# A change to a kernel

A Trainium2 kernel in raw Bass. Each change is traced through the code before it is run; then its result is given, and at the end why.

## The inputs

From the reference program:

~~~python
kernel_name = 'mk_seq_preln_d2_jaxref_r8_327f8a'
~~~

The reference program's inputs, by name, type and shape:

~~~text
L0_attn_h: float32 [4, 1024, 128]
L0_attn_W0: float32 [128, 384]
L0_attn_W1: float32 [128, 384]
L0_ffn_router_w: float32 [128, 8]
L0_ffn_router_b: float32 [8]
L0_ffn_W1: float32 [8, 128, 512]
L0_ffn_b1: float32 [8, 512]
L0_ffn_W2: float32 [8, 512, 128]
L0_ffn_b2: float32 [8, 128]
L1_attn_rms1_w: float32 [128]
L1_attn_rms2_w: float32 [128]
L1_attn_in_proj_w: float32 [512, 128]
L1_attn_conv_w: float32 [256, 4]
L1_attn_conv_b: float32 [256]
L1_attn_x_proj_w: float32 [40, 256]
L1_attn_dt_proj_w: float32 [256, 8]
L1_attn_dt_proj_b: float32 [256]
L1_attn_A_log: float32 [256, 16]
L1_attn_D_skip: float32 [256]
L1_attn_out_proj_w: float32 [128, 256]
L1_attn_fc1_w: float32 [256, 128]
L1_attn_fc1_b: float32 [256]
L1_attn_fc2_w: float32 [256, 256]
L1_attn_fc2_b: float32 [256]
L1_attn_fc3_w: float32 [128, 256]
L1_attn_fc3_b: float32 [128]
L1_ffn_wqkv: float32 [2, 128, 1536]
L1_ffn_q_scale: float32 [2, 64]
L1_ffn_k_scale: float32 [2, 64]
L1_ffn_wo: float32 [2, 512, 128]
L1_ffn_ln_g: float32 [2, 128]
L1_ffn_ln_b: float32 [2, 128]
L1_ffn_w1: float32 [2, 128, 682]
L1_ffn_b1: float32 [2, 682]
L1_ffn_w2: float32 [2, 341, 128]
L1_ffn_b2: float32 [2, 128]
~~~

## The kernel

This version passes the check below. Parts that the changes do not touch are left out, as marked.

~~~python
from collections import namedtuple
from contextlib import ExitStack
import numpy as np
import concourse.bass as bass
from concourse import mybir
F32 = mybir.dt.float32
BF16 = mybir.dt.bfloat16
U32 = mybir.dt.uint32
ACT = mybir.ActivationFunctionType
ALU = mybir.AluOpType
AX_X = mybir.AxisListType.X
P = 128
SEQS = 4
T = 1024
CH = 512
CHUNKS = T // CH
ALL = SEQS * T
EPS_LN = 1e-5
EPS_RMS = 1e-6
PRIME = 2
def done(t):
    return t + 1 + PRIME
def freed(t):
    return t - 1 + PRIME
def cols(t, width=CH):
    return bass.ds(t * width, width)
# ... lines 27 to 42 left out
        (loaded,) = semaphores(ctx, nc, "init", "loaded")
# ... lines 44 to 51 left out
def layer_norm(nc, mem, name, source, into, shifted=False, rms_into=None, loads=(), arriving=None):
    centre, mean = mem["centre"], mem["mean"]
    AHEAD = 4
# ... lines 55 to 58 left out
    with ExitStack() as ctx:
        def sb(what, shape):
            return ctx.enter_context(nc.sbuf_tensor(f"{name}_{what}", shape, F32))
        kinds = 1 if rms_into is None else 2
        square = sb("square", [P, AHEAD, CH])
        log = sb("log", [P, AHEAD, kinds, CH])
        rstd = sb("rstd", [P, AHEAD, kinds, CH])
        hs = sb("shifted", [P, SEQS, 1 + T]) if shifted else None
        bank = [ctx.enter_context(nc.psum_tensor(f"{name}_bank{n}", [P, CH], F32)) for n in range(8)]
        loaded, moved, centred, squared, variance, logged, rooted, through = semaphores(
            ctx, nc, name, "loaded moved centred squared variance logged rooted through")
# ... lines 70 to 109 left out
        def _(act):
# ... lines 111 to 113 left out
            for b in range(0, ALL // (AHEAD * CH)):
                for m in range(AHEAD + 1):
# ... lines 116 to 119 left out
                    if m >= 1:
# ... lines 121 to 123 left out
                        if kinds == 2:
                            last = nc.scalar.activation(log[:, m - 1, 1], bank[AHEAD + m - 1][:], ACT.Ln,
                                                        scale=1.0 + EPS_RMS, bias=EPS_RMS * EPS_LN)
# ... lines 127 to 153 left out
def returned_rows(mem, t):
    return mem["branch"][:, t * CH:(t + 1) * CH].rearrange("p (j d) -> p j d", d=P)
def return_and_norm(nc, mem, name, source, into, rms_into, loads):
    centre, mean, ident = mem["centre"], mem["mean"], mem["ident"]
    returned = mem["returned"]
    RING = 4
    CHUNKS_IN = ALL // CH
    with ExitStack() as ctx:
        def sb(what, shape):
            return ctx.enter_context(nc.sbuf_tensor(f"{name}_{what}", shape, F32))
        square = sb("square", [P, RING, CH])
        log = sb("log", [P, RING, 2, CH])
        rstd = sb("rstd", [P, RING, 2, CH])
        bank = [ctx.enter_context(nc.psum_tensor(f"{name}_bank{n}", [P, CH], F32)) for n in range(8)]
        loaded, back, added, centred, squared, variance, logged, rooted, through = semaphores(
# ... lines 169 to 173 left out
        def _(sp):
            for to, of in loads:
                sp.dma_start(to, of).then_inc(loaded, 16)
            sp.wait_ge(loaded, 16 * len(loads))
        @block.tensor
        def _(pe):
            for i in range(CHUNKS_IN + 2):
                t = lagging(i, 0)
                if t is not None:
# ... lines 183 to 191 stand in the diff
                    pe.wait_ge(added, t + 1)
                    if t >= RING:
                        pe.wait_ge(through, t - RING + 1)
                    nc.tensor.matmul(bank[t % RING][:], centre[:], source[:, cols(t)], start=True, stop=True
                                     ).then_inc(centred, 1)
                t = lagging(i, 2)
                if t is not None:
                    pe.wait_ge(squared, t + 1)
# ... lines 200 to 202 left out
        def _(act):
            act.preload_act_table_set("natural_log_exp_and_others")
            for i in range(CHUNKS_IN + 1):
# ... lines 206 to 212 left out
                if t is not None:
                    act.wait_ge(variance, t + 1)
                    nc.scalar.activation(log[:, t % RING, 0], bank[RING + t % RING][:], ACT.Ln, bias=EPS_LN)
                    nc.scalar.activation(log[:, t % RING, 1], bank[RING + t % RING][:], ACT.Ln,
                                         scale=1.0 + EPS_RMS, bias=EPS_RMS * EPS_LN).then_inc(logged, 1)
# ... lines 218 to 238 left out
def min_gru(ctx, nc, mem, dram):
    x = mem["x"]
    LAYERS = ((0, 0), (1, 2))
    def sb(name, shape, dt=F32):
        return ctx.enter_context(nc.sbuf_tensor(f"gru_{name}", shape, dt))
# ... lines 244 to 248 left out
    cand, update, keep, gate, value, scan, mix = (
        sb(name, [P, 2, 2, CH]) for name in "cand update keep gate value scan mix".split())
    bank = [[ctx.enter_context(nc.psum_tensor(f"gru_bank{layer}{g}", [P, CH], F32)) for g in range(3)]
            for layer in range(2)]
    names = "gates cand update gate keep low fed value scan off gated h".split()
    s = {name: semaphores(ctx, nc, "gru", f"{name}_0 {name}_1") for name in names}
    (x_done,) = semaphores(ctx, nc, "gru", "x_done")
# ... lines 256 to 276 left out
    def scalar_program(between, behind):
        prime(act, "cand update gate keep")
        def step(b, k, live):
            for layer, lag in LAYERS:
                if live(lag):
                    t = b * 2 + k - lag
                    act.wait_ge(s["gates"][layer], done(t))
                    act.wait_ge(s["h"][layer], freed(t))
                    for to, name, g, scale in ((cand, "cand", 0, 1.0), (update, "update", 1, 1.0),
                                               (gate, "gate", 1, -1.0), (keep, "keep", 2, 1.0)):
                        nc.scalar.activation(to[:, layer, k], bank[layer][g][:], ACT.Sigmoid, scale=scale
                                             ).then_inc(s[name][layer], 1)
                if layer == 0:
# ... lines 290 to 296 stand in the diff
            if live(3):
                t = b * 2 + k - 3
# ... lines 299 to 304 stand in the diff
                    pool.wait_ge(s["scan"][layer], done(t))
                    if layer == 0:
                        pool.wait_ge(s["h"][0], freed(t))
                    else:
                        pool.wait_ge(x_done, freed(t))
                    nc.gpsimd.tensor_tensor(mix[:, layer, k], scan[:, layer, k], h[layer][:, cols(t)],
                                            ALU.subtract).then_inc(s["off"][layer], 1)
            behind(b * 2 + k)
        steps(pool, step, CHUNKS, 3)
    def vector_program(between, behind):
        prime(dve, "low fed value scan gated h")
        def step(b, k, live):
# ... lines 317 to 332 left out
            for layer, t in mixed:
                dve.wait_ge(s["gated"][layer], done(t))
                to = h[1][:, cols(t)] if layer == 0 else mix[:, 1, 1 - k]
# ... lines 336 to 358 left out
MOE = ("cleared_tile cleared centred squared variance varied rooted logits scaled biased best "
       "same preferred first chosen turned rows "
       "ranked placed carried earlier own_slot slots blocks ends expert_no clipped "
       "block_expert edges shift shifted start fills filled_to filled "
       "scattered spare owned emptied loaded0 loaded1 columns_turned columns picked up act down out stored0 stored1")
E = 8
PARTS = 4
TOKEN_TILES = ALL // P
# ... lines 367 to 376 stand in the diff
ROW = P + 1
REGION = ALL + P
SPARE_BLOCKS = BLOCKS - TOKEN_TILES
def gru_and_experts(nc, mem, dram):
    with ExitStack() as ctx:
        def sb(name, shape):
            return ctx.enter_context(nc.sbuf_tensor(f"moe_{name}", shape, F32))
        w = {"w1": sb("w1", [P, E, PARTS * P]), "w2": sb("w2", [P, E, PARTS * P]), "b1": sb("b1", [P, E, PARTS]),
             "b2": sb("b2", [P, E, P]), "router": sb("router", [P, E]), "router_b": sb("router_b", [P, E]),
             "order": sb("order", [P, E]), "before": sb("before", [P, P]), "ones": sb("ones", [P, P]),
             "index": sb("index", [P, BLOCKS]), "numbers": sb("numbers", [P, TOKEN_TILES + 1]),
             "edge": sb("edge", [P, E, TOKEN_TILES])}
# ... lines 389 to 400 left out
def experts(ctx, nc, mem, dram, w, loads, gru):
    x, mean, ident, centre = mem["x"], mem["mean"], mem["ident"], mem["centre"]
    LAST_CHUNK = 2 * SEQS - 1
    def sb(name, shape, dt=F32):
        return ctx.enter_context(nc.sbuf_tensor(f"moe_{name}", shape, dt))
    w1, w2, b1, b2, router, router_b, order, before, ones, index, numbers, edge = (w[name] for name in (
# ... lines 407 to 426 stand in the diff
    ends = sb("ends", [1, E])
    passed = sb("passed", [1, BLOCKS, E])
    expert_no = sb("expert_no", [1, BLOCKS])
    block_expert = sb("block_expert", [1, BLOCKS], U32)
    skipped = sb("skipped", [1, BLOCKS])
    block_start = sb("block_start", [1, BLOCKS], U32)
    fill_start = sb("fill_start", [1, E], U32)
    slot_rows = gru.scan[:].rearrange("p l k c -> p (l k c)")[:, 0:2 * GROUP * ROW].rearrange(
# ... lines 435 to 439 left out
    b2_now = gru.keep[:, 1].rearrange("p k (j n) -> p (k j) n", n=P)
    hidden = gru.update[:, 1].rearrange("p k (c n) -> p k c n", n=P)
    out_rows = gru.gate[:, 1].rearrange("p k (j n) -> p k j n", n=P)
    to_experts = nc.dram_tensor("moe_to_experts", (E * REGION + SPARE_BLOCKS * P, ROW), F32, kind="Internal").ap()
# ... lines 444 to 470 stand in the diff
            sp.dma_start(to, of).then_inc(small if n < SMALL else later, 16)
        sp.wait_ge(s["cleared_tile"], 1)
        for n in range(SPARE_BLOCKS // GROUP):
            at = E * REGION + n * GROUP * P
            sp.dma_start(to_experts[at:at + GROUP * P].rearrange("(j p) d -> p j d", p=P), empty[:]
                         ).then_inc(s["cleared"], 16)
# ... lines 477 to 483 stand in the diff
        sp.wait_ge(s["filled"], 16 * E)
        sp.wait_ge(s["start"], 1)
        sp.wait_ge(s["scattered"], 16 * TOKEN_TILES)
        for n in range(2 * PAIRS):
# ... lines 488 to 544 stand in the diff
                turn(ending(r), 1)
            if opening(r) is not None:
                for k in range(PAIR):
                    centring(opening(r), k)
# ... lines 549 to 557 stand in the diff
        pe.wait_ge(s["rows"], LAST_CHUNK + 1)
        pe.wait_ge(s["fills"], 1)
        pe.wait_ge(later, 16 * (len(loads) - SMALL))
        for b in range(0, PAIRS):
            for g in range(2):
                n = b * 2 + g
                pe.wait_ge(loaded[g], (b + 1) * 16 * GROUP)
                pe.wait_ge(s["columns"], freed(n))
# ... lines 566 to 568 left out
            for m in range(2 * GROUP + 1):
                if m < 2 * GROUP:
# ... lines 571 to 575 left out
                    pe.wait_ge(s["act"], freed(i))
# ... lines 577 to 581 left out
                if m >= 1:
                    i = b * 2 * GROUP + m - 1
                    g, j = divmod(m - 1, GROUP)
                    if j == 0:
# ... lines 586 to 591 stand in the diff
                                                start=c == 0, stop=c == PARTS - 1)
                    last.then_inc(s["down"], 1)
    @block.scalar
    def _(act):
# ... lines 596 to 631 stand in the diff
                for k in range(PAIR):
# ... lines 633 to 643 stand in the diff
                nc.scalar.activation(columns[:, g], bank[g][:], ACT.Copy).then_inc(s["columns"], 1)
            for m in range(2 * GROUP):
                i = b * 2 * GROUP + m
                act.wait_ge(s["up"], done(i))
                act.wait_ge(s["down"], freed(i))
                for c in range(PARTS):
                    last = nc.scalar.activation(hidden[:, m % 2, c], bank[2 + m % 2][:, c * P:(c + 1) * P],
                                                ACT.Gelu, bias=b1_now[:, m % 4, c:c + 1])
                last.then_inc(s["act"], 1)
# ... lines 653 to 680 stand in the diff
                pool.wait_ge(stored[(g - 1) % 2], 16 * GROUP * ((g - 1) // 2 + 1))
                pool.sem_inc(s["emptied"], 1)
    @block.vector
    def _(dve):
# ... lines 685 to 744 stand in the diff
            if ending(r) is not None:
                place(ending(r))
# ... lines 747 to 756 stand in the diff
        dve.wait_ge(s["fills"], 1)
        nc.vector.tensor_reduce(blocks[:], further[:], AX_X, ALU.add).then_inc(s["blocks"], 1)
        dve.wait_ge(s["blocks"], 1)
        nc.vector.tensor_tensor_scan(ends[:], ones[0:1, 0:E], blocks[:], 0.0, ALU.mult, ALU.add
# ... lines 761 to 802 left out
        def result(b, g):
            dve.wait_ge(s["emptied"], freed(b * 2 + g))
            dve.wait_ge(s["down"], done(b * 2 * GROUP + g * GROUP + GROUP - 1))
            nc.vector.tensor_tensor(out_rows[:, g], bank[4 + g][:].rearrange("p (j d) -> p j d", j=GROUP),
                                    b2_now[:, g * GROUP:(g + 1) * GROUP], ALU.add).then_inc(s["out"], 1)
        BEHIND = 2
        for m in range(2 * GROUP):
            pick(0, m)
            if m == GROUP + BEHIND - 1:
                result(0, 0)
        for b in range(1, PAIRS):
            for m in range(2 * GROUP):
                pick(b, m)
                if m == GROUP + BEHIND - 1:
# ... lines 817 to 823 stand in the diff
        "weights fc3 fc1_folded squared power logged rstd normed up hidden0 half hidden1 down x "
        "centred spread_squared variance spread_logged rooted ready operands")
STATES = 16
CHUNK_STEPS = STATES
ALL_STEPS = 2 * SEQS * STATES
POST = STATES + 4
LAST_STEP = POST + (2 * SEQS - 1) * STATES + 16
APART = (2, 5, 8, 11, 15)
OPENS, EVERY = ALL_STEPS, 3
AHEAD, BEHIND = 2, 4
# ... lines 834 to 841 left out
def home(ctx, nc):
    return {name: ctx.enter_context(nc.sbuf_tensor(f"home_{name}", [P, 2, ALL], F32)) for name in ("dt", "u", "z")}
def mamba_and_attention(nc, mem, dram):
    ident, branch = mem["ident"], mem["branch"]
    x, mean, centre = mem["x"], mem["mean"], mem["centre"]
    RING = 4
    B_RING = 3
    C0, DA0, Y0, W0, W1 = 1, 2, 4, 6, 7
    with ExitStack() as ctx:
        ring = ExitStack()
        def kept(name, shape):
            return ctx.enter_context(nc.sbuf_tensor(f"ssm_{name}", shape, F32))
        def sb(name, shape, dt=F32):
            return ring.enter_context(nc.sbuf_tensor(f"ssm_{name}", shape, dt))
# ... lines 856 to 865 left out
        unit = sb("unit", [64, 1])
# ... lines 867 to 879 left out
        parts = sb("parts", [P, ALL], BF16)
# ... lines 881 to 890 left out
        low = b_all[0:64, 1:3]
# ... lines 892 to 894 left out
        pair = [ring.enter_context(nc.psum_tensor(f"ssm_bank{n}", [P, 2, CH], F32)) for n in range(4)]
        bank = [pair[n // 2][:, n % 2] for n in range(8)]
        s = dict(zip(SSM.split(), semaphores(ctx, nc, "ssm", SSM)))
        r = dict(zip(SCAN.split(), semaphores(ctx, nc, "scan", SCAN)))
        b_stored = semaphores(ctx, nc, "ssm", "b_stored0 b_stored1")
# ... lines 900 to 915 left out
        def _(sp):
# ... lines 917 to 924 left out
            FROM = POST + (SEQS - 1) * STATES + 24
            for i in range(ALL_STEPS + 2):
# ... lines 927 to 949 left out
                if FROM <= i < FROM + len(loads):
                    to, of = loads[i - FROM]
# ... lines 952 to 963 left out
        def _(pe):
            for name in "uz dbc dtraw".split():
                pe.sem_inc(s[name], PRIME)
            pe.wait_ge(s["folded"], 1)
            for b in range(0, SEQS):
                for k in range(2):
                    t = b * 2 + k
                    pe.wait_ge(s["z"], freed(t))
                    for m in range(4):
# ... lines 973 to 983 stand in the diff
                                                start=half == 0, stop=half == 1)
                    last.then_inc(s["dbc"], 1)
                for k in range(2):
# ... lines 987 to 992 stand in the diff
                    last.then_inc(s["dtraw"], 1)
            pe.wait_ge(s["parts"], done(2 * SEQS - 1))
            pe.wait_ge(s["dt"], done(2 * SEQS - 1))
# ... lines 996 to 1080 left out
        def _(act):
            for name in "raw tap z u low hi size small dtlog".split():
                act.sem_inc(s[name], PRIME)
            for n in b_stored:
                act.sem_inc(n, 16)
            act.preload_act_table_set("natural_log_exp_and_others")
# ... lines 1087 to 1092 stand in the diff
                    act.wait_ge(s["uz"], done(t))
                    act.wait_ge(s["conv"], freed(t))
                    act.wait_ge(s["raw"], freed(t + 1))
                    if k == 1:
                        nc.scalar.activation(raw[1][:, :, 0:3], raw[0][:, :, CH:CH + 3], ACT.Copy)
# ... lines 1098 to 1100 left out
                    act.wait_ge(s["u"], freed(t))
                    for half in range(2):
                        last = nc.scalar.activation(conv[:, k, half], bank[4 * k + half][:], ACT.Identity,
                                                    scale=conv_w[:, half, 3:4], bias=conv_b[:, half:half + 1])
                    last.then_inc(s["tap"], 1)
# ... lines 1106 to 1111 stand in the diff
                    for half in range(2):
                        last = nc.scalar.activation(u[:, half, cols(t - 1)], conv[:, 1 - k, half], ACT.Silu)
                    last.then_inc(s["u"], 1)
# ... lines 1115 to 1127 stand in the diff
                    act.wait_ge(s["dt"], freed(t))
                    nc.scalar.activation(size[:, k], pair[1 + k][:], ACT.Abs).then_inc(s["size"], 1)
                    act.wait_ge(s["size"], done(t))
                    nc.scalar.activation(size[:, k], size[:, k], ACT.Exp, scale=-1.0).then_inc(s["small"], 1)
                    act.wait_ge(s["small"], done(t))
                    nc.scalar.activation(size[:, k], size[:, k], ACT.Ln, bias=1.0).then_inc(s["dtlog"], 1)
            act.wait_ge(s["decay_ready"], 1)
            act.wait_ge(s["dt"], done(2 * SEQS - 1))
            act.wait_ge(s["dtraw"], done(2 * SEQS - 1))
            def log_and_root(t, of, to, logged, rooted):
                at = chunk_of(dt[:, 1], t)
# ... lines 1139 to 1142 left out
            for i in range(LAST_STEP + 1):
                if real(i - 2):
                    t, n = divmod(i - 2, STATES)
                    for half in range(2):
                        if real(i - 3):
                            act.wait_ge(r[f"state{half}"], up_to(i - 3))
                        nc.scalar.activation(bank[DA0 + half][:], chunk_of(dt[:, half], t), ACT.Exp,
                                             scale=decay[:, half, n:n + 1]).then_inc(r[f"da{half}"], 1)
# ... lines 1151 to 1272 left out
                    nc.vector.tensor_scalar(parts[96:128, cols(t)], rest[96:128, k], 1.0, None, ALU.mult).then_inc(s["parts"], 1)
# ... lines 1274 to 1351 left out
    def sb(name, shape, dt=F32):
        return ctx.enter_context(nc.sbuf_tensor(f"ffn_{name}", shape, dt))
# ... lines 1354 to 1388 left out
    for c, (first, size) in enumerate(HID_PARTS):
# ... lines 1390 to 1393 left out
        for to, of in ((0, 32), (32, 0)):
# ... lines 1395 to 1404 left out
    x, branch, ident, centre, mean = (mem[name] for name in ("x", "branch", "ident", "centre", "mean"))
    def sb(name, shape, dt=F32):
        return ctx.enter_context(nc.sbuf_tensor(f"at_{name}", shape, dt))
    wqkv, wo, turn, scales, w1, w2, ln_g, ln_b, b1, b2 = (mem[name] for name in (
        "wqkv", "wo", "turn", "scales", "w1", "w2", "ln_g", "ln_b", "b1", "b2"))
    qk, square, prob, qT, pT, oT, hidden, normed = (mem[name] for name in (
        "qk", "square", "prob", "qT", "pT", "oT", "hidden", "normed"))
# ... lines 1412 to 1427 left out
    power = sb("power", [P, CH])
    ln = sb("ln", [P, CH])
    rstd = sb("rstd", [P, CH])
# ... lines 1431 to 1437 left out
    sp, pe, act, pool, dve = nc.sync, nc.tensor, nc.scalar, nc.gpsimd, nc.vector
# ... lines 1439 to 1443 left out
        c, phase = divmod(g - FIRST - step, PER_CHUNK)
# ... lines 1445 to 1459 left out
        for to, name in ((eye16, "eye16"), (mask, "mask")):
# ... lines 1461 to 1517 left out
    def centring(c):
        pe.wait_ge(s["hs2"], up_to(c, 32))
        pe.wait_ge(s["attended"], up_to(c))
        nc.tensor.matmul(glu[WO_BANK][:], centre[:], sequence(hs2, c), start=True, stop=True
                         ).then_inc(s["centred"], 1)
# ... lines 1523 to 1529 left out
        first, size = HID_PARTS[p]
# ... lines 1531 to 1692 left out
        for p, (first, size) in enumerate(HID_PARTS):
# ... lines 1694 to 1841 left out
        to = chunk_of(branch, c) if c < LAYER_CHUNKS else chunk_of(x, c)
# ... lines 1843 to 1925 left out
        mem = {name: ctx.enter_context(nc.sbuf_tensor(name, shape, F32)) for name, shape in (
            ("x", [P, ALL]), ("branch", [P, ALL]), ("centre", [P, P]), ("mean", [P, P]), ("ident", [P, P]))}
# ... lines 1928 to 1938 left out
    mean = np.full((P, P), 1.0 / P, np.float32)
    pick = np.zeros((P, 32, P), np.float32)
    for first in (0, 64, 96):
# ... lines 1942 to 1946 left out
    first = masked | ((np.arange(TILE)[:, None] < WINDOW) & (np.arange(TILE)[None, :] >= WINDOW))
# ... lines 1948 to 1953 left out
    scale = base[None, :] ** ((t - T // 2) / np.float32(WINDOW // 2))[:, None]
    turn = np.zeros((2, T, 2, HEAD), np.float32)
# ... lines 1956 to 1958 left out
    turn = turn.reshape(2, TILES, P, 2, HEAD).transpose(2, 0, 1, 3, 4)
    bf16 = mybir.dt.np(BF16)
    order = np.arange(E, 0, -1, dtype=np.float32)[None, :]
    numbers = (np.arange(TOKEN_TILES + 1)[None, :] * P + np.arange(P)[:, None]).astype(np.float32)
    index = np.arange(BLOCKS, dtype=np.float32)[None, :]
    edge = (np.arange(E)[:, None] * REGION + np.arange(TOKEN_TILES)[None, :] * P).astype(np.float32)
# ... lines 1965 to 1969 left out
    dbc = np.zeros((2 * P, P), x_proj.dtype)
    dbc[:, 32:40] = x_proj[:, 0:8]
    for first in (0, 64, 96):
# ... lines 1973 to 2023 left out
    result = run_bass_kernel_spmd(nc, [arrays], core_ids=[0]).results[0]["out_x"]
    return np.ascontiguousarray(np.asarray(result).T).reshape(SEQS, T, P)
~~~

## The check

Each version is built for the chip and then run in the instruction-level simulator with its race detector on. The run must end, and the outputs must be finite and agree with the reference within bounds. A version can fail by a data race, a semaphore race, a deadlock, NaN or inf, wrong values, a read of memory that it has not written, or a refusal by the build. The simulator fills memory that was never written with NaN and refuses most reads of bytes that still belong to an earlier tile. The race detector takes semaphore waits and drains, with what follows from them, as order. Queue order serves between TensorE's matmuls and transposes, except in the row-tile case below; on another engine it does not order a compute instruction's write after an earlier compute instruction's read, whatever the distance. It also counts as data races, when nothing orders them, two engines on one PSUM bank and 32-partition quadrant, reads included; two matmuls from different row tiles of one tiling mode into one bank and quadrant; and two Pool instructions in which different Q7 cores both read or both write the same 16 partitions, the cores being counted from each operand's start partition. A wait on an engine's compute instruction covers its earlier compute instructions. Most reads of SBUF or PSUM bytes last written under another tensor's name are refused, padding included.

## Change 1, to the kernel above

~~~diff
--- before.py
+++ after.py
@@ -183,9 +183,9 @@
                     pe.wait_ge(returned[t], 16)
                     if t >= RING:
                         pe.wait_ge(logged, t - RING + 1)
+                    to = bank[RING + t % RING][:].rearrange("q (p j) -> q j p", j=CH // P)
                     for j in range(CH // P):
-                        last = nc.tensor.transpose(bank[RING + t % RING][:, j * P:(j + 1) * P], returned_rows(mem, t)[:, j],
-                                                   ident[:])
+                        last = nc.tensor.transpose(to[:, j], returned_rows(mem, t)[:, j], ident[:])
                     last.then_inc(back, 1)
                 t = lagging(i, 1)
                 if t is not None:
@@ -290,7 +290,7 @@
                     between(b * 2 + k)
             behind(b * 2 + k)
         steps(act, step, CHUNKS, 3)
-    def gpsimd_program(behind):
+    def gpsimd_program(between, behind):
         prime(pool, "off")
         pool.sem_inc(x_done, PRIME)
         def step(b, k, live):
@@ -299,6 +299,7 @@
                 pool.wait_ge(s["h"][1], done(t))
                 nc.gpsimd.tensor_tensor(x[:, cols(t)], x[:, cols(t)], mix[:, 1, 1 - k], ALU.add
                                         ).then_inc(x_done, 1)
+            between(b * 2 + k)
             for layer, lag in LAYERS:
                 if live(lag):
                     t = b * 2 + k - lag
@@ -367,10 +368,9 @@
 PER = CH // P
 GROUP = 4
 PAIR = 2
-PAIRED = PAIR * PER
+FRONTS = ((0, 1), (2, 3), (4, 5), (6,), (7,))
+PAIRS_OF_CHUNKS = 3
 OPENING = 4
-LAST_PAIR = ALL // CH // PAIR - 1
-GRU_STEPS = ALL // CH + 3
 SMALL = 10
 PAIRS = -(-(TOKEN_TILES + E - 1) // (2 * GROUP))
 BLOCKS = PAIRS * 2 * GROUP
@@ -407,20 +407,20 @@
         "w1", "w2", "b1", "b2", "router", "router_b", "order", "before", "ones", "index", "numbers", "edge"))
     square = sb("square", [P, PAIR, CH])
     centred = sb("centred", [P, PAIR, CH])
-    power = sb("power", [P, PAIRED])
-    rstd = sb("rstd", [P, 2, PAIRED])
+    power = sb("power", [P, PAIR * PER])
+    rstd = sb("rstd", [P, 2, PAIR * PER])
     slots_before = sb("slots_before", [P, BLOCKS])
     spare = sb("spare", [P, 2, GROUP])
     owners = sb("owners", [P, BLOCKS], U32)
     empty = sb("empty", [P, GROUP, ROW])
-    logits = sb("logits", [P, PAIRED, E])
-    best = sb("best", [P, PAIRED])
-    chosen = sb("chosen", [P, 2, E, 1 + PAIRED])
-    earlier = sb("earlier", [P, 2, E, 1 + PAIRED])
-    going = sb("going", [P, E, 1 + PAIRED])
+    all_logits = sb("logits", [P, PAIR * PER, E])
+    all_best = sb("best", [P, PAIR * PER])
+    going = {n: sb(f"going{n}", [P, E, 1 + n * PER]) for n in (1, PAIR)}
+    chosen, earlier = ([sb(f"{name}{p}", [P, E, 1 + len(of) * PER]) for p, of in enumerate(FRONTS)]
+                       for name in ("chosen", "earlier"))
     rows = sb("rows", [P, TOKEN_TILES, ROW])
-    placed = sb("placed", [P, PAIRED, E])
-    own_slot = sb("own_slot", [P, PAIRED])
+    all_placed = sb("placed", [P, PAIR * PER, E])
+    all_own_slot = sb("own_slot", [P, PAIR * PER])
     slots = sb("slots", [P, TOKEN_TILES], U32)
     further = sb("further", [1, E, TOKEN_TILES])
     blocks = sb("blocks", [1, E])
@@ -444,27 +444,32 @@
     from_experts = nc.dram_tensor("moe_from_experts", (ALL + BLOCKS * P, P), F32, kind="Internal").ap()
     bank = [ctx.enter_context(nc.psum_tensor(f"moe_bank{n}", [P, CH], F32)) for n in range(2)]
     bank += gru.bank[0] + gru.bank[1]
-    TURN, ROUTE = 0, 1
-    of_variance = bank[ROUTE][:, 0:PAIRED]
-    of_logits = bank[ROUTE][:, PAIRED:PAIRED + PAIRED * E].rearrange("p (j e) -> p j e", e=E)
-    RANKS = PAIRED + PAIRED * E
-    of_rank = bank[ROUTE][:, RANKS:RANKS + PAIRED * E].rearrange("p (j e) -> p j e", e=E)
-    filled_regions = bank[ROUTE][0:1, RANKS + PAIRED * E:RANKS + (PAIRED + 1) * E]
+    TURN, ROUTE = (0, 0, 0, 2, 4), (1, 1, 1, 3, 1)
+    def tiles(p):
+        return len(FRONTS[p]) * PER
+    def of_variance(p):
+        return bank[ROUTE[p]][:, 0:tiles(p)]
+    def of_logits(p):
+        n = tiles(p)
+        return bank[ROUTE[p]][:, n:n + n * E].rearrange("p (j e) -> p j e", e=E)
+    def of_rank(p, more=0):
+        n = tiles(p)
+        return bank[ROUTE[p]][:, n + n * E:n + n * E + (n + more) * E].rearrange("p (j e) -> p j e", e=E)
+    filled_regions = of_rank(4, 1)[0:1, PER]
     s = dict(zip(MOE.split(), semaphores(ctx, nc, "moe", MOE)))
     loaded, stored = (s["loaded0"], s["loaded1"]), (s["stored0"], s["stored1"])
     small, later = semaphores(ctx, nc, "moe", "small later")
     block = ctx.enter_context(nc.Block())
     def opening(r):
         p, phase = divmod(r - OPENING, 2)
-        return p if phase == 0 and 0 <= p <= LAST_PAIR else None
+        return p if phase == 0 and 0 <= p < PAIRS_OF_CHUNKS else None
     def following(r):
         return opening(r - 1)
     def ending(r):
         return opening(r - 2)
     def ended(r):
         return opening(r - 3)
-    def nothing(r):
-        pass
+    LAST_STEP_OF_GRU = LAST_CHUNK + 3
     @block.sync
     def _(sp):
         for n, (to, of) in enumerate(loads):
@@ -477,7 +482,7 @@
         sp.wait_ge(small, 16 * SMALL)
         sp.wait_ge(later, 16 * (len(loads) - SMALL))
         sp.wait_ge(s["filled_to"], 1)
-        for e in range(E):
+        for e in range(E // 2):
             at = sp.value_load(fill_start[0:1, e:e + 1], min_val=0, max_val=E * REGION - P)
             sp.dma_start(to_experts[bass.ds(at, P)], empty[:, 0]).then_inc(s["filled"], 16)
         sp.wait_ge(s["cleared"], 16 * (SPARE_BLOCKS // GROUP))
@@ -488,57 +493,62 @@
             if n >= 2:
                 sp.wait_ge(s["columns_turned"], n - 1 + PRIME)
                 sp.wait_ge(s["owned"], n - 1)
-            for j in range(GROUP):
+            for j in range(GROUP if n >= 2 else GROUP // 2):
                 at = sp.value_load(block_start[0:1, n * GROUP + j:n * GROUP + j + 1], min_val=0,
                                    max_val=E * REGION + (SPARE_BLOCKS - 1) * P)
                 sp.dma_start(slot_rows[:, n % 2, j], to_experts[bass.ds(at, P)]).then_inc(loaded[n % 2], 16)
         for n in range(2):
             sp.wait_ge(stored[n], 16 * GROUP * PAIRS)
         for t in range(2 * SEQS):
-            sp.dma_start(returned_rows(mem, t), from_experts[t * CH:(t + 1) * CH].rearrange("(j p) d -> p j d", p=P)
+            sp.dma_start(returned_rows(mem, t), from_experts[t * CH:(t + 1) * CH].rearrange("(p j) d -> p j d", p=P)
                          ).then_inc(mem["returned"][t], 16)
     @block.tensor
     def _(pe):
         for name in "columns_turned up down".split():
             pe.sem_inc(s[name], PRIME)
         def centring(p, k):
-            t = p * PAIR + k
+            t = FRONTS[p][k]
             pe.wait_ge(gru.x_done, done(t))
-            if p >= 1:
-                if k == 0:
-                    pe.wait_ge(s["rows"], p * PAIR)
-                else:
-                    pe.wait_ge(s["placed"], p)
-            nc.tensor.matmul(bank[(TURN, ROUTE)[k]][:], centre[:], x[:, t * CH:(t + 1) * CH], start=True, stop=True
-                             ).then_inc(s["centred"], 1)
+            if p == 3:
+                for name in "fed gate keep".split():
+                    pe.wait_ge(gru.s[name][0], done(LAST_CHUNK))
+            elif k == 1:
+                pe.wait_ge(s["placed"], p)
+            elif 1 <= p < 3:
+                pe.wait_ge(s["rows"], FRONTS[p][0])
+            nc.tensor.matmul(bank[(TURN[p], ROUTE[p])[k]][:], centre[:], x[:, t * CH:(t + 1) * CH],
+                             start=True, stop=True).then_inc(s["centred"], 1)
         def route(p):
-            pe.wait_ge(s["squared"], (p + 1) * PAIR)
+            pe.wait_ge(s["squared"], FRONTS[p][-1] + 1)
             if p == 0:
                 pe.wait_ge(small, 16 * SMALL)
-            for k in range(PAIR):
+            if p == 4:
+                pe.wait_ge(s["placed"], 3)
+            for k, t in enumerate(FRONTS[p]):
                 for j in range(PER):
                     n = k * PER + j
-                    last = nc.tensor.matmul(of_variance[:, n:n + 1], square[:, k, j * P:(j + 1) * P], mean[:, 0:1],
-                                            start=True, stop=True)
+                    last = nc.tensor.matmul(of_variance(p)[:, n:n + 1], square[:, t % 2, j * P:(j + 1) * P],
+                                            mean[:, 0:1], start=True, stop=True)
             last.then_inc(s["variance"], 1)
-            for k in range(PAIR):
+            for k, t in enumerate(FRONTS[p]):
                 for j in range(PER):
-                    last = nc.tensor.matmul(of_logits[:, k * PER + j], centred[:, k, j * P:(j + 1) * P], router[:],
-                                            start=True, stop=True)
+                    last = nc.tensor.matmul(of_logits(p)[:, k * PER + j], centred[:, t % 2, j * P:(j + 1) * P],
+                                            router[:], start=True, stop=True)
             last.then_inc(s["logits"], 1)
         def turn(p, k):
+            t = FRONTS[p][k]
             if k == 1:
-                pe.wait_ge(s["rows"], p * PAIR + 1)
+                pe.wait_ge(s["rows"], t)
             for j in range(PER):
-                last = nc.tensor.transpose(bank[TURN][:, j * P:(j + 1) * P], centred[:, k, j * P:(j + 1) * P], ident[:])
+                last = nc.tensor.transpose(bank[TURN[p]][:, j * P:(j + 1) * P], centred[:, t % 2, j * P:(j + 1) * P],
+                                           ident[:])
             last.then_inc(s["turned"], 1)
         def rank(p):
             pe.wait_ge(s["earlier"], p + 1)
-            nc.tensor.matmul(bank[ROUTE][:, RANKS:RANKS + (PAIRED + 1) * E].rearrange("p (j e) -> p e j", e=E), ones[:],
-                             earlier[:, p % 2], start=True, stop=False, skip_group_check=True)
-            nc.tensor.matmul(bank[ROUTE][:, RANKS:RANKS + PAIRED * E].rearrange("p (j e) -> p e j", e=E), before[:],
-                             chosen[:, p % 2, :, 1:], start=False, stop=True, skip_group_check=True
-                             ).then_inc(s["ranked"], 1)
+            nc.tensor.matmul(of_rank(p, 1).rearrange("p j e -> p e j"), ones[:], earlier[p][:],
+                             start=True, stop=False, skip_group_check=True)
+            nc.tensor.matmul(of_rank(p).rearrange("p j e -> p e j"), before[:], chosen[p][:, :, 1:],
+                             start=False, stop=True, skip_group_check=True).then_inc(s["ranked"], 1)
         def behind(r):
             if ending(r) is not None:
                 rank(ending(r))
@@ -549,9 +559,17 @@
             if following(r) is not None:
                 route(following(r))
                 turn(following(r), 0)
+            if r == LAST_STEP_OF_GRU - 1:
+                centring(3, 0)
+            if r == LAST_STEP_OF_GRU:
+                route(3)
+                centring(4, 0)
+                turn(3, 0)
+                rank(3)
+                route(4)
+                turn(4, 0)
+                rank(4)
         gru.tensor_program(behind)
-        for r in range(GRU_STEPS, GRU_STEPS + 2):
-            behind(r)
         for name in "fed gate keep".split():
             for layer in range(2):
                 pe.wait_ge(gru.s[name][layer], done(LAST_CHUNK))
@@ -586,6 +604,10 @@
                         pe.wait_ge(s["out"], freed(b * 2 + g))
                     pe.wait_ge(s["act"], done(i))
                     to = bank[4 + g][:, j * P:(j + 1) * P]
+                    if i >= BLOCKS - GROUP // 2:
+                        if i == BLOCKS - GROUP // 2:
+                            pe.wait_ge(s["out"], done(b * 2))
+                        to = bank[4][:, j * P:(j + 1) * P]
                     for c in range(PARTS):
                         last = nc.tensor.matmul(to, hidden[:, (m - 1) % 2, c],
                                                 w2_now[:, (m - 1) % 4, c * P:(c + 1) * P],
@@ -596,36 +618,39 @@
         for name in "columns act".split():
             act.sem_inc(s[name], PRIME)
         def squared(p, k):
-            act.wait_ge(s["centred"], p * PAIR + k + 1)
-            of = bank[(TURN, ROUTE)[k]]
-            if p >= 1:
-                act.wait_ge(s["logits"], p)
-                act.wait_ge(s["turned"], (p - 1) * PAIR + k + 1)
-            nc.scalar.activation(square[:, k], of[:], ACT.Square)
-            nc.scalar.activation(centred[:, k], of[:], ACT.Copy).then_inc(s["squared"], 1)
+            t = FRONTS[p][k]
+            act.wait_ge(s["centred"], t + 1)
+            of = bank[(TURN[p], ROUTE[p])[k]]
+            if t >= 2:
+                act.wait_ge(s["turned"], t - 1)
+            nc.scalar.activation(square[:, t % 2], of[:], ACT.Square)
+            nc.scalar.activation(centred[:, t % 2], of[:], ACT.Copy).then_inc(s["squared"], 1)
         def varied(p):
             act.wait_ge(s["logits"], p + 1)
             if p >= 2:
                 act.wait_ge(s["scaled"], p - 1)
             act.preload_act_table_set("natural_log_exp_and_others")
-            nc.scalar.activation(power[:], of_variance, ACT.Ln, bias=EPS_LN).then_inc(s["varied"], 1)
+            nc.scalar.activation(power[:, 0:tiles(p)], of_variance(p), ACT.Ln, bias=EPS_LN).then_inc(s["varied"], 1)
             act.wait_ge(s["varied"], p + 1)
-            nc.scalar.activation(rstd[:, p % 2], power[:], ACT.Exp, scale=-0.5).then_inc(s["rooted"], 1)
-            if following(GRU_STEPS) != p:
+            nc.scalar.activation(rstd[:, p % 2, 0:tiles(p)], power[:, 0:tiles(p)], ACT.Exp, scale=-0.5
+                                 ).then_inc(s["rooted"], 1)
+            if p < PAIRS_OF_CHUNKS - 1:
                 act.preload_act_table_set("sigmoid_and_others")
         def turned(p, k):
-            t = p * PAIR + k
+            t = FRONTS[p][k]
             act.wait_ge(s["turned"], t + 1)
             act.wait_ge(s["rooted"], p + 1)
             act.wait_ge(s["cleared_tile"], 1)
             for j in range(PER):
-                last = nc.scalar.activation(rows[:, t * PER + j, 0:P], bank[TURN][:, j * P:(j + 1) * P], ACT.Copy,
+                last = nc.scalar.activation(rows[:, t * PER + j, 0:P], bank[TURN[p]][:, j * P:(j + 1) * P], ACT.Copy,
                                             scale=rstd[:, p % 2, k * PER + j:k * PER + j + 1])
             last.then_inc(s["rows"], 1)
         def between(r):
             if ending(r) is not None:
                 turned(ending(r), 0)
         def behind(r):
+            if r == LAST_STEP_OF_GRU:
+                squared(3, 0)
             if ending(r) is not None:
                 turned(ending(r), 1)
             if opening(r) is not None:
@@ -633,11 +658,27 @@
                     squared(opening(r), k)
             if following(r) is not None:
                 varied(following(r))
+            if r == LAST_STEP_OF_GRU:
+                varied(3)
+                squared(4, 0)
+                turned(3, 0)
+                varied(4)
+                turned(4, 0)
         gru.scalar_program(between, behind)
-        for r in range(GRU_STEPS, GRU_STEPS + 2):
-            between(r)
-            behind(r)
         act.preload_act_table_set("gelu_and_others")
+        act.wait_ge(s["filled_to"], 1)
+        for e in range(E // 2, E):
+            at = act.value_load(fill_start[0:1, e:e + 1], min_val=0, max_val=E * REGION - P)
+            act.dma_start(to_experts[bass.ds(at, P)], empty[:, 0]).then_inc(s["filled"], 16)
+        act.wait_ge(s["cleared"], 16 * (SPARE_BLOCKS // GROUP))
+        act.wait_ge(s["filled"], 16 * E)
+        act.wait_ge(s["start"], 1)
+        act.wait_ge(s["scattered"], 16 * TOKEN_TILES)
+        for n in range(2):
+            for j in range(GROUP // 2, GROUP):
+                at = act.value_load(block_start[0:1, n * GROUP + j:n * GROUP + j + 1], min_val=0,
+                                    max_val=E * REGION + (SPARE_BLOCKS - 1) * P)
+                act.dma_start(slot_rows[:, n % 2, j], to_experts[bass.ds(at, P)]).then_inc(loaded[n % 2], 16)
         for b in range(0, PAIRS):
             for g in range(2):
                 act.wait_ge(s["columns_turned"], done(b * 2 + g))
@@ -653,28 +694,37 @@
     @block.gpsimd
     def _(pool):
         pool.sem_inc(s["emptied"], PRIME)
-        def scatter(p, k):
-            t = p * PAIR + k
+        def scatter(p, k, first, last):
+            t = FRONTS[p][k]
             pool.wait_ge(s["cleared_tile"], 1)
             pool.wait_ge(s["rows"], t + 1)
             pool.wait_ge(s["slots"], p + 1)
-            for n in range(t * PER, (t + 1) * PER):
+            for n in range(t * PER + first, t * PER + last):
                 nc.gpsimd.indirect_dma_start(to_experts, bass.IndirectOffsetOnAxis(slots[:, n:n + 1], 0),
                                              rows[:, n], None).then_inc(s["scattered"], 16)
+        def between(r):
+            if ending(r) is not None:
+                scatter(ending(r), 0, 0, PER // 2)
+            if ended(r) is not None:
+                scatter(ended(r), 1, 0, PER // 2)
         def behind(r):
             if ending(r) is not None:
-                scatter(ending(r), 0)
+                scatter(ending(r), 0, PER // 2, PER)
             if ended(r) is not None:
-                scatter(ended(r), 1)
-        gru.gpsimd_program(behind)
-        for r in range(GRU_STEPS, GRU_STEPS + 3):
-            behind(r)
+                scatter(ended(r), 1, PER // 2, PER)
+            if r == LAST_STEP_OF_GRU:
+                scatter(2, 1, 0, PER)
+                scatter(3, 0, 0, PER)
+                scatter(4, 0, 0, PER)
+        gru.gpsimd_program(between, behind)
         pool.wait_ge(s["scattered"], 16 * TOKEN_TILES)
         for n in range(BLOCKS):
             g, j = divmod(n, GROUP)
             if j == 0:
                 pool.wait_ge(s["owned"], g + 1)
                 pool.wait_ge(s["out"], g + 1 + PRIME)
+            if n == BLOCKS - GROUP // 2:
+                pool.wait_ge(s["out"], g + 2 + PRIME)
             nc.gpsimd.indirect_dma_start(from_experts, bass.IndirectOffsetOnAxis(owners[:, n:n + 1], 0),
                                          out_rows[:, g % 2, j], None).then_inc(stored[g % 2], 16)
             if j == GROUP - 1 and g >= 1:
@@ -685,60 +735,63 @@
         for name in "picked out".split():
             dve.sem_inc(s[name], PRIME)
         nc.vector.memset(empty[:, :, 0:P], 0.0)
-        nc.vector.memset(going[:, :, 1:], 1.0)
-        nc.vector.memset(going[:, :, 0:1], 0.0)
+        for n in (1, PAIR):
+            nc.vector.memset(going[n][:, :, 1:], 1.0)
+            nc.vector.memset(going[n][:, :, 0:1], 0.0)
         def ready():
             dve.wait_ge(small, 16 * SMALL)
             nc.vector.tensor_copy(empty[:, :, P], numbers[:, TOKEN_TILES:].broadcast_to([P, GROUP]))
             nc.vector.tensor_copy(rows[:, :, P], numbers[:, 0:TOKEN_TILES]).then_inc(s["cleared_tile"], 1)
             nc.vector.tensor_scalar(slots_before[:], index[:], float(P), None, ALU.mult)
-            nc.vector.tensor_scalar(chosen[:, 0, :, 0], edge[:, :, 0], 1.0 / P, None, ALU.mult
+            nc.vector.tensor_scalar(chosen[0][:, :, 0], edge[:, :, 0], 1.0 / P, None, ALU.mult
                                     ).then_inc(s["edges"], 1)
         def choose(p):
+            n = tiles(p)
+            logits, best, to = all_logits[:, 0:n], all_best[:, 0:n], chosen[p]
             dve.wait_ge(s["rooted"], p + 1)
             dve.wait_ge(s["logits"], p + 1)
             if p == 0:
                 dve.wait_ge(s["edges"], 1)
-            nc.vector.tensor_tensor(logits[:], of_logits, rstd[:, p % 2].unsqueeze(2).broadcast_to([P, PAIRED, E]),
+            nc.vector.tensor_tensor(logits, of_logits(p), rstd[:, p % 2, 0:n].unsqueeze(2).broadcast_to([P, n, E]),
                                     ALU.mult).then_inc(s["scaled"], 1)
             dve.wait_ge(s["scaled"], p + 1)
-            nc.vector.tensor_tensor(logits[:], logits[:], router_b[:].unsqueeze(1).broadcast_to([P, PAIRED, E]),
+            nc.vector.tensor_tensor(logits, logits, router_b[:].unsqueeze(1).broadcast_to([P, n, E]),
                                     ALU.add).then_inc(s["biased"], 1)
             dve.wait_ge(s["biased"], p + 1)
-            nc.vector.tensor_reduce(best[:], logits[:], AX_X, ALU.max).then_inc(s["best"], 1)
+            nc.vector.tensor_reduce(best, logits, AX_X, ALU.max).then_inc(s["best"], 1)
             dve.wait_ge(s["best"], p + 1)
-            nc.vector.tensor_tensor(logits[:], logits[:], best[:].unsqueeze(2).broadcast_to([P, PAIRED, E]),
+            nc.vector.tensor_tensor(logits, logits, best.unsqueeze(2).broadcast_to([P, n, E]),
                                     ALU.is_equal).then_inc(s["same"], 1)
             dve.wait_ge(s["same"], p + 1)
-            nc.vector.tensor_tensor(logits[:], logits[:], order[:].unsqueeze(1).broadcast_to([P, PAIRED, E]),
+            nc.vector.tensor_tensor(logits, logits, order[:].unsqueeze(1).broadcast_to([P, n, E]),
                                     ALU.mult).then_inc(s["preferred"], 1)
             dve.wait_ge(s["preferred"], p + 1)
-            nc.vector.tensor_reduce(best[:], logits[:], AX_X, ALU.max).then_inc(s["first"], 1)
+            nc.vector.tensor_reduce(best, logits, AX_X, ALU.max).then_inc(s["first"], 1)
             dve.wait_ge(s["first"], p + 1)
-            if p >= 2:
-                dve.wait_ge(s["ranked"], p - 1)
-            nc.vector.tensor_tensor(chosen[:, p % 2, :, 1:].rearrange("p e j -> p j e"), logits[:],
-                                    best[:].unsqueeze(2).broadcast_to([P, PAIRED, E]), ALU.is_equal
+            nc.vector.tensor_tensor(to[:, :, 1:].rearrange("p e j -> p j e"), logits,
+                                    best.unsqueeze(2).broadcast_to([P, n, E]), ALU.is_equal
                                     ).then_inc(s["chosen"], 1)
             dve.wait_ge(s["chosen"], p + 1)
             if p >= 1:
                 dve.wait_ge(s["carried"], p)
-            nc.vector.tensor_tensor_scan(earlier[:, p % 2].rearrange("p e j -> p (e j)"),
-                                         going[:].rearrange("p e j -> p (e j)"),
-                                         chosen[:, p % 2].rearrange("p e j -> p (e j)"), 0.0,
+            nc.vector.tensor_tensor_scan(earlier[p][:].rearrange("p e j -> p (e j)"),
+                                         going[len(FRONTS[p])][:].rearrange("p e j -> p (e j)"),
+                                         to[:].rearrange("p e j -> p (e j)"), 0.0,
                                          ALU.mult, ALU.add).then_inc(s["earlier"], 1)
-            if p < LAST_PAIR:
+            if p + 1 < len(FRONTS):
                 dve.wait_ge(s["earlier"], p + 1)
-                nc.vector.tensor_copy(chosen[:, (p + 1) % 2, :, 0], earlier[:, p % 2, :, PAIRED]
-                                      ).then_inc(s["carried"], 1)
+                nc.vector.tensor_copy(chosen[p + 1][:, :, 0], earlier[p][:, :, n]).then_inc(s["carried"], 1)
         def place(p):
+            n = tiles(p)
+            placed, own_slot = all_placed[:, 0:n], all_own_slot[:, 0:n]
             dve.wait_ge(s["ranked"], p + 1)
-            nc.vector.tensor_tensor(placed[:], of_rank, chosen[:, p % 2, :, 1:].rearrange("p e j -> p j e"), ALU.mult
+            nc.vector.tensor_tensor(placed, of_rank(p), chosen[p][:, :, 1:].rearrange("p e j -> p j e"), ALU.mult
                                     ).then_inc(s["placed"], 1)
             dve.wait_ge(s["placed"], p + 1)
-            nc.vector.tensor_reduce(own_slot[:], placed[:], AX_X, ALU.add).then_inc(s["own_slot"], 1)
+            nc.vector.tensor_reduce(own_slot, placed, AX_X, ALU.add).then_inc(s["own_slot"], 1)
             dve.wait_ge(s["own_slot"], p + 1)
-            nc.vector.tensor_copy(slots[:, p * PAIRED:(p + 1) * PAIRED], own_slot[:]).then_inc(s["slots"], 1)
+            nc.vector.tensor_copy(slots[:, FRONTS[p][0] * PER:FRONTS[p][0] * PER + n], own_slot
+                                  ).then_inc(s["slots"], 1)
         def between(r):
             if r == OPENING:
                 ready()
@@ -747,10 +800,12 @@
         def behind(r):
             if following(r) is not None:
                 choose(following(r))
+            if r == LAST_STEP_OF_GRU:
+                choose(3)
+                place(3)
+                choose(4)
+                place(4)
         gru.vector_program(between, behind)
-        for r in range(GRU_STEPS, GRU_STEPS + 2):
-            between(r)
-            behind(r)
         nc.vector.tensor_copy(fill_start[:], filled_regions).then_inc(s["filled_to"], 1)
         nc.vector.tensor_tensor(further[:], filled_regions.unsqueeze(2)
                                 .broadcast_to([1, E, TOKEN_TILES]), edge[0:1], ALU.is_gt).then_inc(s["fills"], 1)
@@ -817,7 +872,13 @@
                     result(b, 0)
                 if m == BEHIND - 1:
                     result(b - 1, 1)
-        result(PAIRS - 1, 1)
+        dve.wait_ge(s["emptied"], freed(2 * PAIRS - 1))
+        for of, first in ((5, 0), (4, GROUP // 2)):
+            dve.wait_ge(s["down"], done(BLOCKS - GROUP + first + GROUP // 2 - 1))
+            blocks_of = slice(first, first + GROUP // 2)
+            nc.vector.tensor_tensor(out_rows[:, 1, blocks_of],
+                                    bank[of][:].rearrange("p (j d) -> p j d", j=GROUP)[:, blocks_of],
+                                    b2_now[:, GROUP:][:, blocks_of], ALU.add).then_inc(s["out"], 1)
 SSM = ("folded zeroed decay decay_ready uz raw tap z conv0 conv1 "
        "conv u dbc low hi rest1 mid rest2 parts dtraw size small dtlog dt")
 SCAN = ("dtu c da0 da1 dbu state0 state1 carried seen seen_apart y gated out branch "
@@ -973,11 +1034,11 @@
                         last = nc.tensor.matmul(bank[4 * k + m][:], in_w[:, m * P:(m + 1) * P], x0[:, cols(t)],
                                                 start=True, stop=True)
                     last.then_inc(s["uz"], 1)
-            pe.wait_ge(s["z"], done(2 * SEQS - 1))
-            pe.wait_ge(s["u"], done(2 * SEQS - 1))
+            pe.wait_ge(s["z"], done(2 * SEQS - 2))
             for b in range(0, SEQS):
                 for k in range(2):
                     t = b * 2 + k
+                    pe.wait_ge(s["u"], done(t))
                     pe.wait_ge(s["rest1"], freed(t))
                     for half in range(2):
                         last = nc.tensor.matmul(bank[k][:], dbc_w[:, half], u[:, half, cols(t)],
@@ -987,6 +1048,8 @@
                     t = b * 2 + k
                     pe.wait_ge(s["low"], done(t))
                     pe.wait_ge(s["dt"], freed(t))
+                    if t == 1:
+                        pe.wait_ge(s["z"], done(2 * SEQS - 1))
                     for half in range(2):
                         last = nc.tensor.matmul(bank[2 + 2 * k + half][:], dt_w[32:41, half * P:(half + 1) * P],
                                                 low[32:41, k], start=True, stop=True)
@@ -1087,6 +1150,14 @@
             nc.scalar.activation(decay[:], a_log[:], ACT.Exp).then_inc(s["decay"], 1)
             act.preload_act_table_set("silu_and_others")
             act.wait_ge(s["zeroed"], 1)
+            def reduced(b):
+                for k in range(2):
+                    t = b * 2 + k
+                    act.wait_ge(s["dbc"], done(t))
+                    act.wait_ge(s["dtraw"], freed(t))
+                    act.wait_ge(b_stored[k], b * 16 + 16)
+                    nc.scalar.activation(low[:, k], bank[k][0:64, :], ACT.Identity, bias=unit[:]).then_inc(s["low"], 1)
+                    nc.scalar.activation(parts[:, cols(t)], bank[k][:], ACT.Copy).then_inc(s["hi"], 1)
             def step(b, k, live):
                 t = b * 2 + k
                 if live(0):
@@ -1106,6 +1177,8 @@
                     for half in range(2):
                         last = nc.scalar.activation(z[:, half, cols(t)], bank[4 * k + 2 + half][:], ACT.Silu)
                     last.then_inc(s["z"], 1)
+                else:
+                    reduced(0)
                 if live(1):
                     act.wait_ge(s["conv"], done(t - 1))
                     act.wait_ge(s["zeroed"], 1)
@@ -1115,13 +1188,8 @@
             steps(act, step, 2, 1)
             act.preload_act_table_set("natural_log_exp_and_others")
             for b in range(0, SEQS):
-                for k in range(2):
-                    t = b * 2 + k
-                    act.wait_ge(s["dbc"], done(t))
-                    act.wait_ge(s["dtraw"], freed(t))
-                    act.wait_ge(b_stored[k], b * 16 + 16)
-                    nc.scalar.activation(low[:, k], bank[k][0:64, :], ACT.Identity, bias=unit[:]).then_inc(s["low"], 1)
-                    nc.scalar.activation(parts[:, cols(t)], bank[k][:], ACT.Copy).then_inc(s["hi"], 1)
+                if b >= 1:
+                    reduced(b)
                 for k in range(2):
                     t = b * 2 + k
                     act.wait_ge(s["dtraw"], done(t))
~~~

### Trace

1. Hunks in order.
   - return_and_norm: transposes now write `to[:, j]`, column step 4.
   - `gpsimd_program` takes `between`.
   - Constants: `FRONTS` is five fronts over chunks 0..7.
   - Tiles: `chosen` and `earlier` become per-front tiles, and `going` one tile per front size.
   - Banks: `TURN=(0,0,0,2,4)`, `ROUTE=(1,1,1,3,1)`.
   - SP/ACT: fills are split 4/4, and the first slot loads 2/2 per group.
   - `from_experts` is read as `(p j) d`.
   - PE, ACT, Pool and DVE run fronts 3 and 4 inside step 10, but for PE's `centring(3, 0)` at step 9.
   - The last two down blocks use bank 4, and the last result is split in two.
   - Mamba: narrower `z`/`u` waits on PE, and `reduced(0)` moves ahead of u(7).

2. Return layout. Partition p, part j holds row t*512+4p+j. Transpose j puts partition p at column 4p+j, so column c holds token t*512+c. These are fp32 transposes, and the Trainium skill's pairing rule concerns only 1- and 2-byte elements. The values agree.

3. Step numbers. `opening` gives p=0,1,2 at r=4,6,8, `ending` gives r=6,8,10, and the last GRU step is 7+3=10. Pool scatters chunk 0 at r=6, chunk 1 at 7, chunk 2 at 8, chunk 3 at 9, and chunks 4 to 7 at 10. That is 32 scatters, matching `16 * TOKEN_TILES`.

4. Could Pool's `between` deadlock at r=8? scatter(1,0) needs rows 3 and slots 2. place(1) needs ranked 2, from PE's rank(1), issued before centring(2,0). x_done(5) is incremented before Pool's `between`. Printed waits form no cycle. The inner DVE and PE GRU lines are left out.

5. Bank 2 at r=9. centring(3,0) waits on `fed gate keep` of layer 0 at done(7). ACT issues cand and update before gate, so banks 2, 3 and 4 are free of GRU readers. centring(4,0) has only the x_done wait, but follows on PE and inherits this.

6. PE at r=10: rank(2), turn(2,1), route(3), centring(4,0), turn(3,0), rank(3), route(4), turn(4,0), rank(4). ACT: turned(2,0), squared(3,0), turned(2,1), varied(3), squared(4,0), turned(3,0), varied(4), turned(4,0). Counts: centred 7 and 8, squared 7 and 8, rows 5,6,7,8, turned 5..8. Each wait is met by an instruction earlier in this interleaving: route(3) needs squared 7, which needs centred 7 from r=9. rank(3) needs earlier 4, which needs rooted 4, which needs logits 4. No cycle.

7. Bank 1 reuse by route(4): it waits `placed` 3, after DVE's read of of_rank(2). rank(4) waits earlier 5, behind rooted 5 and scaled 5. Bank 3: rank(3) waits earlier 4 likewise. Bank 0: centring(2,0) waits rows 4, and turn(2,1) waits rows 5.

8. Is `square`/`centred` overwritten early, with the logits wait gone? squared for t=6 waits turned 5, chunk 4's transpose, which PE issues after route(2). For t=7, turned 6 covers chunk 5. MATMULs complete in program order per the Trainium skill's TensorE page, so the reads are over.

9. Same-engine write after read on ACT. varied(4) writes rstd slot 0, read by turned(2,0). It waits logits 5. PE had waited squared 8, an ACT instruction after turned(2,0), so this is ordered. `power`: Exp(3) precedes squared(4,0), the same chain. varied(3) on slot 1: rows 4 went through centring(2,0). Closed.

10. DVE. `own_slot` written by place(3) follows the slots copy of place(2). ranked 4 follows earlier 4, which DVE issues after that copy. place(4) follows ranked 5 likewise. `logits` and `best` close on the `chosen` wait. `chosen[p + 1][:, :, 0]` is written from column n and the scan waits carried p. Column 0 of going resets each expert.

11. Rank layout for p=4: n=4, ranks at columns 36..75. `filled_regions` is j=4, columns 68..75, written by the `ones` matmul over earlier's five columns. These are totals plus region base, as before.

12. Table sets: varied(2) at r=9 leaves the ln/exp set active. The last sigmoids are layer 1, t=7, at r=9 before `behind`. Step 10 needs Copy, Square, Ln and Exp only.

13. ACT DMAs. Fills read `empty` after `filled_to`, which DVE issues after filling it. Slot loads repeat SP's cleared, filled, start and scattered waits. `loaded[0]` reaches 64 only with all four loads. SP's n=2 load waits columns_turned 3, after PE's wait for 64, so no foreign increment can stand in. n=3 is alike. SP's `filled` 128 needs ACT, which waits only on filled_to there. No cycle. The two queues are both HWDGE, which the Trainium skill's DMA page allows.

14. Tail: BLOCKS=40. i=38 and 39 go to bank 4 parts 2 and 3, after `out` 11, which is result(4,0) (8+1+2). That result needs down 35, already issued. The final DVE pieces wait down(37) on bank 5 and down(39) on bank 4, adding b2 blocks 4..5 and 6..7. `out` becomes 12 and 13. Pool waits 12 at n=36 and 13 at n=38. The DMA reads halves 0..1 while DVE writes 2..3, which are disjoint bytes.

15. Mamba banks. dbc uses banks 0 and 1; z(6) follows tap(6) on ACT and covers their readers. dtraw(0) uses banks 2 and 3, freed by z(6). dtraw(1) uses 4 and 5, and has the added z done(7). Each dbc(t) waits u done(t).

16. reduced(0) runs at step 8: dbc(0) and dbc(1) need u(0), u(1) and z(6); dtraw freed needs 1 and 2, primed; b_stored 16 is primed. No dependence on u(7), so no deadlock. Does anything released by `low` or `hi` overwrite `conv[:, 1]`, which u(7) still reads? The declarations of `rest`, `b_all` and `conv` are left out. The printed lines show no shared bytes, so this stays a residual risk. `unit` has a hidden writer.

17. Space: chosen, earlier and going grow from 360 to 704 floats, 1376 bytes per partition before padding. The total cannot be formed.

18. Forecast: every printed access found an ordering. The riskiest is varied(4)'s write of rstd slot 0, closed by `pe.wait_ge(s["squared"], FRONTS[p][-1] + 1)`. The remaining doubt is a hidden alias near reduced(0). A pass is expected.

Verdict before the run: it passes the check (chance of passing: 80 in 100).

### Result

The version passed the check. It also gave the right result on a Trainium2 chip.

## Why change 1 passed

A near version deadlocked:

~~~text
DeadlockException: Deadlock detected!
simulate(): machine quiescent with 28 timeline(s) still parked — deadlock:
  Core 0: PE waits for ACT, ACT waits for PE.
  Core 0: PE is stuck at I-1100 (Matmult, kernel.py:519): moe_rows (Sem149) is 6 and must be >= 7. ACT I-1865 (A
~~~

From that version to this one:

~~~diff
--- before.py
+++ after.py
@@ -515,5 +515,5 @@
             elif k == 1:
                 pe.wait_ge(s["placed"], p)
-            elif p >= 1:
+            elif 1 <= p < 3:
                 pe.wait_ge(s["rows"], FRONTS[p][0])
             nc.tensor.matmul(bank[(TURN[p], ROUTE[p])[k]][:], centre[:], x[:, t * CH:(t + 1) * CH],
~~~

The place that could most easily have broken is `centring(4, 0)`. In the last GRU step PE issues `route(3)`, `centring(4, 0)`, `turn(3, 0)`. ACT issues `varied(3)`, `squared(4, 0)`, `turned(3, 0)`. Chunk 6's rows come from `turned(3, 0)`, which is behind both `squared(4, 0)` on ACT and PE's `turn(3, 0)`.

`elif 1 <= p < 3:` leaves front 4 without a `rows` wait. The near version's `elif p >= 1:` makes it wait for `FRONTS[4][0]`, which is 7. After `turned(2, 1)` the count is 6. The seventh increment needs ACT past `squared(4, 0)`, whose `act.wait_ge(s["centred"], t + 1)` asks for 8 from the blocked matmul. The message fits: `moe_rows` "is 6 and must be >= 7", PE and ACT waiting on each other. Its ACT side is cut off; the instruction is likely the one in `squared(4, 0)`.

The omitted wait is not needed for safety. `TURN[4]` is 4, a bank no earlier front uses. It is `gru.bank[0][2]`, and PE already waited at `centring(3, 0)` for layer 0's `fed gate keep` to reach `done(LAST_CHUNK)`.

The rule, from the code and the message: a wait cannot be met when its increment sits behind, on another in-order queue, something that the waiting instruction must produce.

The trace in hindsight. The forecast was right. Steps 5 and 6 decided it: step 5 found that front 4 has "only the x_done wait" and is safe in bank 4, and step 6 laid out both queues and found no cycle. 

Recounted: rows 5 to 8, centred 7 and 8, rank columns 36 to 75, `out` 12 and 13, and 1376 bytes all hold.

Steps 4 and 16 rested partly on left-out lines, and step 17 could form no total. The pass settles, for this check, the doubts about an alias near `reduced(0)` and about space. The chip run adds a right result there.

To carry over. When work of several pipeline fronts is interleaved by hand on two engines, write both issue orders side by side. For each wait kept or dropped, check that its increment does not sit behind something the waiter itself must produce, and that a dropped wait guarded no bank still in use.
